# A change to a kernel

A Trainium2 kernel in raw Bass. Each change is traced through the code before it is run; then its result is given, and at the end why.

## The inputs

From the reference program:

~~~python
kernel_name = 'mk_flamingo_gated_d1_seqx_r8_8a1ce5'
~~~

The reference program's inputs, by name, type and shape:

~~~text
x: float32 [128, 64, 128]
ctx_1024: float32 [128, 64, 128]
g_xattn: float32 [1]
g_ffn: float32 [1]
L0_xattn_Wq: float32 [128, 128]
L0_xattn_Wk: float32 [128, 128]
L0_xattn_Wv: float32 [128, 128]
L0_xattn_Wp: float32 [128, 128]
L0_xattn_bp: float32 [128]
L0_ffn_gate_kernel: float32 [128, 8]
L0_ffn_w0_kernel: float32 [8, 128, 256]
L0_ffn_w1_kernel: float32 [8, 128, 256]
L0_ffn_wo_kernel: float32 [8, 256, 128]
~~~

## The kernel

This version passes the check below. Parts that the changes do not touch are left out, as marked.

~~~python
from contextlib import ExitStack
import concourse.bass as bass
from concourse import mybir
F32 = mybir.dt.float32
BF16 = mybir.dt.bfloat16
F32R = mybir.dt.float32r
U32 = mybir.dt.uint32
ALU = mybir.AluOpType
ACT = mybir.ActivationFunctionType
AX_X = mybir.AxisListType.X
P = 128
NB, S, D = 128, 64, 128
H, DH = 16, 8
NT = NB * S // P
PAIRS = H // 2
E, HID = 8, 256
ET = 2 * P
CAP = NT * P + ET
SPARE = E
ZROWS = E * CAP + SPARE * ET
ROW = D + 2
NET = 2 * NT * P // ET + E
NOWHERE = 2 * NT * P
EPS = 1e-5
SCALE = float(DH) ** -0.5
# ... lines 26 to 29 left out
class Tile:
    def __init__(self, unroll, turn, k):
        self.unroll, self.turn, self.k = unroll, turn, k
        self.val = k if turn is None else unroll * turn + k
    @property
    def lap(self):
        return self.k // self.unroll + (0 if self.turn is None else self.turn)
    def buf(self, n):
        return self.k % n
    def __add__(self, n):
        return Tile(self.unroll, self.turn, self.k + n)
class Pipeline:
    def __init__(self, tiles, behind, ahead, unroll, steady):
        self.tiles, self.unroll, self.steady = tiles, unroll, steady
        self.first, self.last = -ahead, tiles - 1 + behind
        self.turns = (tiles - ahead - steady) // unroll
    def at(self, step, off):
        turn, u = step
        if turn is None:
            return Tile(self.unroll, None, u + off) if 0 <= u + off < self.tiles else None
        return Tile(self.unroll, turn, self.steady + u + off)
    def run(self, eng, body):
        for t in range(self.first, self.steady):
            body((None, t))
        with eng.Fori(0, self.turns) as turn:
            for u in range(self.unroll):
# ... lines 56 to 62 stand in the diff
def wait_for(eng, sem, t, back=0, per=1, part=None):
    v = per * (t.val - back) + (per if part is None else part + 1)
    if isinstance(v, int) and v <= 0:
        return
    eng.wait_ge(sem, v)
def wait_slot(eng, sems, t, per, back=0):
    v = per * (t.lap + 1 - back // t.unroll)
    if isinstance(v, int) and v <= 0:
        return
    eng.wait_ge(sems[t.buf(t.unroll)], v)
def carry(eng):
    eng.nop(nofuse=True)
def flamingo_block(nc, A, out):
    with ExitStack() as ctx:
        def sb(name, shape, dt=F32):
            return ctx.enter_context(nc.sbuf_tensor(name, shape, dt))
        def ps(name, banks=1):
            return ctx.enter_context(nc.psum_tensor(name, [P, banks, 512] if banks > 1 else [P, 512], F32))
        def sem(name):
# ... lines 82 to 87 stand in the diff
        wT = sb("wT", [P, 4, D])
# ... lines 89 to 91 left out
        gcol = sb("gcol", [P, 2])
# ... lines 93 to 107 stand in the diff
        kvr = sb("kvr", [P, 2, 2 * D])
# ... lines 109 to 115 left out
        on = sb("on", [P, 2, D])
        oT = sb("oT", [P, 2, D])
        zp = sb("zp", [P, 4, 2, ROW])
# ... lines 119 to 137 stand in the diff
        psH = [ps("psH0", 2), ps("psH1", 2)]
        psX = ps("psX")
        psK = ps("psK")
        psO = ps("psO")
        psG = ps("psG")
        weights_in, experts_in, tiles_in = sem("weights_in"), sem("experts_in"), sem("tiles_in")
# ... lines 144 to 164 stand in the diff
        ntf = sb("ntf", [P, E])
# ... lines 166 to 184 left out
        count_ps, table_step, filled, e_const = sem("count_ps"), sem("table_step"), sem("filled"), sem("e_const")
# ... lines 186 to 189 left out
        lists, results = A["lists"], A["results"]
        x_d = A["x"].rearrange("b s d -> (b s) d").rearrange("(t p) d -> p t d", p=P)
        c_d = A["ctx_1024"].rearrange("b s d -> (b s) d").rearrange("(t p) d -> p t d", p=P)
        o_d = out.rearrange("b s d -> (b s) d").rearrange("(t p) d -> p t d", p=P)
        def one(ap, t):
            return ap[:, t.val, :] if isinstance(t.val, int) else ap[:, bass.ds(t.val, 1), :].squeeze(1)
# ... lines 196 to 207 left out
        with nc.Block() as block:
            @block.sync
            def _(sp):
                def load(t):
# ... lines 212 to 231 stand in the diff
                    sp.dma_start(wo[:, e, :, :], A["L0_ffn_wo_kernel"][e].rearrange("(k h) d -> h k d", k=2)).then_inc(experts_in, 16)
                sp.wait_ge(e_const, 5)
# ... lines 234 to 256 left out
                def combine_step(s):
                    if t := COMBINE.at(s, 0):
                        wait_for(sp, total_done, t, back=4)
                        carry(sp)
                        sp.dma_start(yy[:, t.buf(4), :, :, :].rearrange("p i j d -> p i (j d)"),
                                     r_d[:, bass.ds(t.val, 1), :, :].squeeze(1)).then_inc(y_in[t.buf(4)], 16)
                COMBINE.run(sp, combine_step)
            @block.tensor
# ... lines 265 to 270 stand in the diff
                pe.wait_ge(wT_sb, 2)
# ... lines 272 to 277 stand in the diff
                            if h == 0:
# ... lines 279 to 281 left out
                            for b in range(2):
                                for g in (2 * h, 2 * h + 1):
                                    r, c = slice(32 * g, 32 * g + 32), slice(b * S, (b + 1) * S)
                                    last = pe.matmul(psH[h][c, g % 2, 0:256], qT[r, t.buf(2), c], kmask[r, t.buf(2), :, c],
                                                     start=True, stop=False, skip_group_check=True)
                            last.then_inc(s_ps, 1)
                    def shift(h):
                        if t := ATTENTION.at(s, 1):
                            wait_for(pe, mx_done, t, per=2, part=h)
                            for g in (2 * h, 2 * h + 1):
                                last = pe.matmul(psH[h][:, g % 2, 0:256], minus[:, :],
# ... lines 293 to 295 left out
                    def turn(h):
                        if t := ATTENTION.at(s, 1):
                            wait_for(pe, exp_done, t, per=2, part=h)
                            for n in range(4):
                                o = 256 + n % 2 * P
                                last = pe.transpose(psH[h][:, n // 2, o:o + P], ex[:, t.buf(2), h, n * P:(n + 1) * P], ident[:, :])
                            last.then_inc(p_ps, 1)
# ... lines 303 to 309 stand in the diff
                            for b in range(2):
                                o = n % 4 * P + b * S
# ... lines 312 to 364 stand in the diff
                def experts_step(s):
                    if t := EXPERTS.at(s, 2):
                        wait_slot(pe, z_in, t, 16)
                        wait_for(pe, ez_sb, t, back=2)
                        for h in range(2):
                            last = pe.transpose(psZ[t.buf(2)][:, h * P:(h + 1) * P], zin[:, t.buf(8), h, 0:D], ident[:, :])
# ... lines 371 to 392 left out
            def _(act):
# ... lines 394 to 405 left out
                act.wait_ge(zero_ready, 3)
                def attention_step(s):
                    def exponentials(h):
# ... lines 409 to 426 stand in the diff
                        for b in range(2):
                            for c in range(2):
                                src = kvr[b * S:(b + 1) * S, t.buf(2), D:2 * D] \
# ... lines 430 to 436 stand in the diff
                        wait_for(act, xc_ps, t)
                        wait_for(act, kv_ps, t, back=2)
                        nc.scalar.copy(xcT[:, t.buf(2), :], psX[:, 0:2 * P]).then_inc(xc_sb, 1)
# ... lines 440 to 444 left out
                    if t := ATTENTION.at(s, -1):
                        wait_for(act, z_ps, t)
                        wait_for(act, lg_ps, t, back=2)
                        nc.scalar.copy(zTs[:, t.buf(2), :], psG[:, P:2 * P]).then_inc(z_sb, 1)
                    if t := ATTENTION.at(s, 3):
                        wait_for(act, q_ps, t)
# ... lines 451 to 459 stand in the diff
                    pad_list(act, e)
                def experts_step(s):
# ... lines 462 to 465 left out
                    if t := EXPERTS.at(s, 0):
                        wait_for(act, y_ps, t)
                        wait_slot(act, y_out, t, 32, back=8)
                        for h in range(2):
                            last = nc.scalar.activation(ys[:, t.buf(8), h, :], psY[t.buf(2)][:, h * D:(h + 1) * D], ACT.Copy,
                                                        scale=zin[:, t.buf(8), h, D + 1:D + 2])
                        last.then_inc(y_sb, 1)
                EXPERTS.run(act, experts_step)
                def combine_step(s):
                    if t := COMBINE.at(s, 0):
                        wait_for(act, total_done, t)
                        act.dma_start(o_c[:, bass.ds(t.val, 1), :, :].squeeze(1), xr_c[:, bass.ds(t.val, 1), :, :].squeeze(1)).then_inc(out_done, 16)
                COMBINE.run(act, combine_step)
                act.wait_ge(out_done, 16 * (NT // CHUNK))
# ... lines 480 to 497 stand in the diff
                            wait_for(dve, s_ps, t, per=2, part=h)
                            wait_for(dve, shift_ps, t, back=1, per=2, part=h)
# ... lines 500 to 507 stand in the diff
                        kv = psK[:, 0:2 * D].rearrange("p (a f) -> p a f", a=2)
                        cs = cosT[:, :].unsqueeze(1).broadcast_to([P, 2, D])
                        nc.vector.tensor_tensor(ropA[:, t.buf(2), :].rearrange("p (a f) -> p a f", a=2), kv, cs, ALU.mult)
                        swapped = psK[:, 0:2 * D].rearrange("p (a f o) -> p a f o", a=2, o=2)[:, :, :, ::-1]
                        sn = sinT[:, :].rearrange("p (f o) -> p f o", o=2).unsqueeze(1).broadcast_to([P, 2, D // 2, 2])
                        nc.vector.tensor_tensor(ropB[:, t.buf(2), :].rearrange("p (a f o) -> p a f o", a=2, o=2),
# ... lines 514 to 528 stand in the diff
                        o = psO[:, 0:PAIRS * VW].rearrange("p (h w) -> p h w", w=DH + 1)
                        nc.vector.reciprocal(rden[:, :], o[:, :, DH]).then_inc(rden_done, 1)
                        wait_for(dve, rden_done, t)
                        nc.vector.tensor_tensor(on[:, t.buf(2), :].rearrange("p (h w) -> p h w", w=DH), o[:, :, 0:DH],
                                                rden[:, :].unsqueeze(2).broadcast_to([P, H, DH]), ALU.mult).then_inc(on_done, 1)
                    if t := ATTENTION.at(s, 2):
                        wait_for(dve, kT_ps, t)
# ... lines 536 to 608 stand in the diff
                dve.wait_ge(table_step, 1)
                nc.vector.tensor_tensor(padrow[:, :], cnt[:, :], base[:, :], ALU.add).then_inc(table_step, 1)
# ... lines 611 to 630 left out
                dve.wait_ge(table_step, 11)
# ... lines 632 to 637 stand in the diff
                        wait_for(dve, b_ps, t, back=2)
                        nc.vector.tensor_copy(wcur[:, t.buf(2), :, :], w01[:, bass.ds(e, 1), :, :].squeeze(1)).then_inc(w_done, 1)
# ... lines 640 to 658 left out
            def _(pool):
                nc.gpsimd.memset(ident[:, :], 0.0).then_inc(ident_ready, 1)
                pool.wait_ge(ident_ready, 1)
# ... lines 662 to 668 stand in the diff
                pool.wait_ge(bias_ready, 1)
                nc.gpsimd.iota(iot[:, :], pattern=[[1, E]], base=0, channel_multiplier=0,
                               allow_small_or_imprecise_dtypes=True).then_inc(route_ready, 1)
# ... lines 672 to 684 left out
                nc.gpsimd.iota(pad[:, :, D:D + 1].bitcast(U32), pattern=[[0, 2], [0, 1]], base=NOWHERE, channel_multiplier=0).then_inc(e_const, 1)
                def attention_step(s):
# ... lines 687 to 739 stand in the diff
                        wait_for(pool, y_sb, t)
                        carry(pool)
# ... lines 742 to 758 left out
def kernel(**inputs):
# ... lines 760 to 765 left out
    for name, a in [(n, inputs[n]) for n in _INS] + list(shape_constants().items()):
        a = _np.ascontiguousarray(a)
        arrays[f"in_{name}_dram"] = a
        args[name] = nc.dram_tensor(f"in_{name}_dram", a.shape, _mybir.dt.from_np(a.dtype), kind="ExternalInput").ap()
    args["lists"] = nc.dram_tensor("lists", (ZROWS, ROW), F32, kind="Internal").ap()
    args["results"] = nc.dram_tensor("results", (2 * NT * P, D), F32, kind="Internal").ap()
# ... lines 772 to 775 left out
~~~

## The check

Each version is built for the chip and then run in the instruction-level simulator with its race detector on. The run must end, and the outputs must be finite and agree with the reference within bounds. A version can fail by a data race, a semaphore race, a deadlock, NaN or inf, wrong values, a read of memory that it has not written, or a refusal by the build. The simulator fills memory that was never written with NaN and refuses most reads of bytes that still belong to an earlier tile.

## Change 1, to the kernel above

~~~diff
--- before.py
+++ after.py
@@ -56,7 +56,7 @@
                 body((turn, u))
         for t in range(self.steady + self.unroll * self.turns, self.last + 1):
             body((None, t))
-ATTENTION = Pipeline(NT, behind=4, ahead=4, unroll=4, steady=9)
+ATTENTION = Pipeline(NT, behind=5, ahead=3, unroll=4, steady=9)
 EXPERTS = Pipeline(NET, behind=1, ahead=2, unroll=8, steady=10)
 CHUNK = 4
 COMBINE = Pipeline(NT // CHUNK, behind=0, ahead=0, unroll=4, steady=4)
@@ -82,6 +82,9 @@
             return ctx.enter_context(nc.semaphore(name))
         xres = sb("xres", [P, NT, D])
         cring = sb("cring", [P, 4, D])
+        xring = sb("xring", [P, 4, D])
+        xb = sb("xb", [P, 4, D])
+        x1r = sb("x1r", [P, 4, D])
         ident = sb("ident", [P, P])
         minus = sb("minus", [P, P], F32R)
         wnat = sb("wnat", [P, 4, D])
@@ -93,15 +96,18 @@
         tg = sb("tg", [P, 2])
         bp = sb("bp", [P, D])
         bpg = sb("bpg", [P, D])
-        mhalf = sb("mhalf", [P, 2])
-        gatew = sb("gatew", [P, D])
+        mhalf = sb("mhalf", [P, 4])
+        gatew = sb("gatew", [P, E])
+        gatec = sb("gatec", [P, E])
+        mean_of = sb("mean_of", [P, P])
+        wst, wmv = sb("wst", [P, 6]), sb("wmv", [P, 2])
         w01 = sb("w01", [P, E, 2, HID])
         wo = sb("wo", [P, E, 2, D])
         st1, st2 = sb("st1", [P, 2, 6]), sb("st2", [P, 2, 6])
-        mv1, mv2 = sb("mv1", [P, 4, 2]), sb("mv2", [P, 2, 2])
-        ve1, ve2 = sb("ve1", [P, 4]), sb("ve2", [P, 2, 1])
-        rs1, rs2 = sb("rs1", [P, 4]), sb("rs2", [P, 2, 1])
-        xn = sb("xn", [P, 2, D])
+        mv = sb("mv", [P, 2, 4, 2])
+        ve = sb("ve", [P, 2, 4])
+        rs = sb("rs", [P, 2, 4])
+        nmr = sb("nmr", [P, 2, 2])
         xcT = sb("xcT", [P, 2, 2 * D])
         ropA = sb("ropA", [P, 2, 2 * D])
         ropB = sb("ropB", [P, 2, 2 * D])
@@ -119,19 +125,19 @@
         zTs = sb("zTs", [P, 2, D])
         top = sb("top", [P, 4, 8])
         idx = sb("idx", [P, 4, 8], U32)
-        idf = sb("idf", [P, 2, 2, 2])
-        gap = sb("gap", [P, 2, 2])
-        egap = sb("egap", [P, 2, 2])
-        den2 = sb("den2", [P, 2])
-        rden2 = sb("rden2", [P, 2])
+        idf = sb("idf", [P, 4, 2])
+        gap = sb("gap", [P, 4])
+        gaps = sb("gaps", [P, 4])
+        egap = sb("egap", [P, 4])
+        den2 = sb("den2", [P, 4])
         iot = sb("iot", [P, E])
         base = sb("base", [P, E])
-        oh = sb("oh", [P, 2, 2, 2, E])
-        chosen = sb("chosen", [P, 2, 2, E], BF16)
-        before = sb("before", [P, 2, 2, E], BF16)
-        place = sb("place", [P, 2, E])
-        hit = sb("hit", [P, 2, 2, E])
-        dest = sb("dest", [P, 2, 2, 2], U32)
+        oh = sb("oh", [P, 4, 2, E])
+        chosen = sb("chosen", [P, 4, E], BF16)
+        before = sb("before", [P, 4, E], BF16)
+        place = sb("place", [P, 4, E])
+        hit = sb("hit", [P, 4, 2, E])
+        dest = sb("dest", [P, 4, 2], U32)
         tokid = sb("tokid", [P, NT, 2], U32)
         lower = sb("lower", [P, P], BF16)
         allone = sb("allone", [P, P], BF16)
@@ -144,21 +150,22 @@
         ident_ready, zero_ready, ones_ready = sem("ident_ready"), sem("zero_ready"), sem("ones_ready")
         minus_ready = sem("minus_ready")
         wT_ps, wT_sb, tanh_ready, bias_ready = sem("wT_ps"), sem("wT_sb"), sem("tanh_ready"), sem("bias_ready")
-        st1_done, mv1_done, ve1_done, rs1_done = sem("st1_done"), sem("mv1_done"), sem("ve1_done"), sem("rs1_done")
-        xn_done, xb_done, xc_ps, xc_sb = sem("xn_done"), sem("xb_done"), sem("xc_ps"), sem("xc_sb")
+        st1_done, mv1_done, ve_done, rs_done, nm_done = sem("st1_done"), sem("mv1_done"), sem("ve_done"), sem("rs_done"), sem("nm_done")
+        xb_done, xc_ps, xc_sb = sem("xb_done"), sem("xc_ps"), sem("xc_sb")
         q_ps, kv_ps, q_sb, rope_done = sem("q_ps"), sem("kv_ps"), sem("q_sb"), sem("rope_done")
         v9_done, kT_ps, k_sb = sem("v9_done"), sem("kT_ps"), sem("k_sb")
         s_ps, mx_done, shift_ps, exp_done = sem("s_ps"), sem("mx_done"), sem("shift_ps"), sem("exp_done")
         p_ps, p_sb, pv_ps, rden_done, on_done = sem("p_ps"), sem("p_sb"), sem("pv_ps"), sem("rden_done"), sem("on_done")
         oT_ps, oT_sb, attn_ps, x1_done = sem("oT_ps"), sem("oT_sb"), sem("attn_ps"), sem("x1_done")
-        st2_done, mv2_done, ve2_done, rs2_done = sem("st2_done"), sem("mv2_done"), sem("ve2_done"), sem("rs2_done")
+        st2_done, mv2_done, wq_step, gate_ps, gate_ready, wo_ready = sem("st2_done"), sem("mv2_done"), sem("wq_step"), sem("gate_ps"), sem("gate_ready"), sem("wo_ready")
         zn_done, z_ps, z_sb, lg_ps, lg_sb = sem("zn_done"), sem("z_ps"), sem("z_sb"), sem("lg_ps"), sem("lg_sb")
-        kvr_done, z2_done, top_done, idf_done = sem("kvr_done"), sem("z2_done"), sem("top_done"), sem("idf_done")
-        oh_done, gap_done, egap_done, chosen_done = sem("oh_done"), sem("gap_done"), sem("egap_done"), sem("chosen_done")
-        before_done, place_ps, den2_done, rden2_done = sem("before_done"), sem("place_ps"), sem("den2_done"), sem("rden2_done")
+        kvr_done, top_done, idf_done = sem("kvr_done"), sem("top_done"), sem("idf_done")
+        oh_done, gap_done, gaps_done, egap_done, chosen_done = sem("oh_done"), sem("gap_done"), sem("gaps_done"), sem("egap_done"), sem("chosen_done")
+        before_done, place_ps, den2_done = sem("before_done"), sem("place_ps"), sem("den2_done")
         weight_done, place_done, hit_done, dest_done = sem("weight_done"), sem("place_done"), sem("hit_done"), sem("dest_done")
         tok_done, route_ready, pad_ready, spare_out = sem("tok_done"), sem("route_ready"), sem("pad_ready"), sem("spare_out")
         row_out = [sem(f"row_out{i}") for i in range(4)]
+        x1_out = [sem(f"x1_out{i}") for i in range(4)]
         pad = sb("pad", [P, 2, ROW])
         cnt = sb("cnt", [P, E])
         ntu = sb("ntu", [P, 2, E], U32)
@@ -212,20 +219,27 @@
                     wait_for(sp, tiles_in, t, back=1, per=32)
                     carry(sp)
                     wait_for(sp, xc_ps, t, back=4)
+                    wait_for(sp, xb_done, t, back=4)
                     carry(sp)
-                    sp.dma_start(one(xres, t), one(x_d, t)).then_inc(tiles_in, 16)
+                    sp.dma_start(xring[:, t.buf(4), :], one(x_d, t)).then_inc(tiles_in, 16)
                     sp.dma_start(cring[:, t.buf(4), :], one(c_d, t)).then_inc(tiles_in, 16)
+                def keep(t):
+                    wait_for(sp, x1_done, t)
+                    carry(sp)
+                    sp.dma_start(one(xres, t), x1r[:, t.buf(4), :]).then_inc(x1_out[t.buf(4)], 16)
                 load(Tile(4, None, 0))
                 for n, w in enumerate(("L0_xattn_Wq", "L0_xattn_Wk", "L0_xattn_Wv", "L0_xattn_Wp")):
                     sp.dma_start(wnat[:, n, :], A[w]).then_inc(weights_in, 16)
                 load(Tile(4, None, 1))
-                sp.wait_ge(zero_ready, 3)
-                sp.dma_start(gatew[:, 0:E], A["L0_ffn_gate_kernel"]).then_inc(weights_in, 16)
-                for t in range(2, 4):
+                sp.dma_start(gatew[:, :], A["L0_ffn_gate_kernel"]).then_inc(weights_in, 16)
+                for t in range(2, 8):
                     load(Tile(4, None, t))
-                with sp.Fori(1, NT // 4) as turn:
+                with sp.Fori(2, NT // 4) as turn:
                     for u in range(4):
                         load(Tile(4, turn, u))
+                        keep(Tile(4, turn, u - 8))
+                for t in range(NT - 8, NT):
+                    keep(Tile(4, None, t))
                 sp.dma_start(w01[:, :, 0, :], A["L0_ffn_w0_kernel"].rearrange("e d h -> d e h")).then_inc(experts_in, 16)
                 sp.dma_start(w01[:, :, 1, :], A["L0_ffn_w1_kernel"].rearrange("e d h -> d e h")).then_inc(experts_in, 16)
                 for e in range(E):
@@ -265,6 +279,7 @@
             def _(pe):
                 pe.wait_ge(weights_in, 16 * 11)
                 pe.wait_ge(ident_ready, 2)
+                pe.wait_ge(wq_step, 3)
                 for n in range(4):
                     last = pe.transpose(psH[0][:, 0, n * D:(n + 1) * D], wnat[:, n, :], ident[:, :])
                 last.then_inc(wT_ps, 1)
@@ -272,6 +287,8 @@
                 pe.wait_ge(ones_ready, 1)
                 pe.wait_ge(minus_ready, 1)
                 pe.wait_ge(route_ready, 5)
+                pe.matmul(psG[:, 0:E], mean_of[:, :], gatew[:, :], start=True, stop=True).then_inc(gate_ps, 1)
+                pe.wait_ge(gate_ready, 1)
                 def attention_step(s):
                     def scores(h):
                         if t := ATTENTION.at(s, 1):
@@ -303,7 +320,7 @@
                     scores(0)
                     scores(1)
                     if t := ATTENTION.at(s, 0):
-                        wait_for(pe, v9_done, t, per=4)
+                        wait_for(pe, v9_done, t)
                         wait_for(pe, x1_done, t, back=1)
                         wait_for(pe, p_sb, t, per=2, part=1)
                         for n in range(PAIRS):
@@ -312,53 +329,51 @@
                                 last = pe.matmul(psO[b * S:(b + 1) * S, n * VW:n * VW + VPAD], pT[:, t.buf(2), n // 4, o:o + S],
                                                  v9[:, t.buf(4), b, n * VW:n * VW + VPAD], start=True, stop=True)
                         last.then_inc(pv_ps, 1)
-                    if (t := ATTENTION.at(s, -2)) and t.buf(2):
-                        q = t.buf(4) // 2
+                    if (t := ATTENTION.at(s, -2)) and t.buf(4) == 3:
                         wait_for(pe, chosen_done, t)
-                        wait_for(pe, before_done, t)
+                        wait_for(pe, before_done, t, back=1)
                         wait_for(pe, lg_sb, t)
-                        pe.matmul(psG[:, 384:384 + 2 * E], lower[:, :], chosen[:, q, :, :], start=True, stop=False)
-                        pe.matmul(psG[:, 384:384 + 2 * E], allone[:, :], before[:, q, :, :], start=False, stop=True).then_inc(place_ps, 2)
+                        pe.matmul(psG[:, 384:384 + 4 * E], lower[:, :], chosen[:, :, :], start=True, stop=False)
+                        pe.matmul(psG[:, 384:384 + 4 * E], allone[:, :], before[:, :, :], start=False, stop=True).then_inc(place_ps, 4)
                     shift(0)
                     if t := ATTENTION.at(s, 2):
                         wait_for(pe, kvr_done, t)
                         pe.transpose(psK[:, 256:384], kvr[:, t.buf(2), 0:D], ident[:, :]).then_inc(kT_ps, 1)
                     shift(1)
                     if t := ATTENTION.at(s, 3):
-                        wait_for(pe, xn_done, t)
                         wait_for(pe, tiles_in, t, per=32)
                         wait_for(pe, q_sb, t, back=1)
-                        pe.transpose(psX[:, 0:P], xn[:, t.buf(2), :], ident[:, :])
+                        pe.transpose(psX[:, 0:P], xring[:, t.buf(4), :], ident[:, :])
                         pe.transpose(psX[:, P:2 * P], cring[:, t.buf(4), :], ident[:, :]).then_inc(xc_ps, 1)
                     if t := ATTENTION.at(s, 0):
                         wait_for(pe, on_done, t)
                         pe.transpose(psO[:, 256:384], on[:, t.buf(2), :], ident[:, :]).then_inc(oT_ps, 1)
                     turn(0)
-                    if t := ATTENTION.at(s, 3):
-                        wait_for(pe, xc_sb, t)
-                        pe.matmul(psX[:, 2 * P:3 * P], wT[:, 0, :], xcT[:, t.buf(2), 0:P], start=True, stop=True).then_inc(q_ps, 1)
                     if t := ATTENTION.at(s, -1):
-                        wait_for(pe, zn_done, t)
+                        wait_for(pe, x1_done, t)
                         wait_for(pe, lg_sb, t, back=1)
-                        if (n := ATTENTION.at(s, -2)) and n.buf(2):
+                        if (n := ATTENTION.at(s, -2)) and n.buf(4) == 3:
                             wait_for(pe, place_done, n)
-                        pe.transpose(psG[:, P:2 * P], zp[:, t.buf(4), 0, 0:D], ident[:, :]).then_inc(z_ps, 1)
+                        pe.transpose(psG[:, P:2 * P], x1r[:, t.buf(4), :], ident[:, :]).then_inc(z_ps, 1)
                     if t := ATTENTION.at(s, 0):
                         wait_for(pe, oT_sb, t)
                         pe.matmul(psO[:, 384:512], oT[:, t.buf(2), :], wT[:, 3, :], start=True, stop=True).then_inc(attn_ps, 1)
                     turn(1)
+                    if t := ATTENTION.at(s, -1):
+                        wait_for(pe, z_sb, t)
+                        pe.matmul(psG[:, 256:256 + E], zTs[:, t.buf(2), :], gatec[:, :], start=True, stop=True).then_inc(lg_ps, 1)
                     if t := ATTENTION.at(s, 3):
+                        wait_for(pe, xc_sb, t)
+                        pe.matmul(psX[:, 2 * P:3 * P], wT[:, 0, :], xcT[:, t.buf(2), 0:P], start=True, stop=True).then_inc(q_ps, 1)
                         wait_for(pe, k_sb, t, back=1)
                         pe.matmul(psK[:, 0:2 * D], xcT[:, t.buf(2), P:2 * P], wT[:, 1:3, :], start=True, stop=True).then_inc(kv_ps, 1)
-                    if t := ATTENTION.at(s, -1):
-                        wait_for(pe, z_sb, t)
-                        pe.matmul(psG[:, 256:384], zTs[:, t.buf(2), :], gatew[:, :], start=True, stop=True).then_inc(lg_ps, 1)
                 ATTENTION.run(pe, attention_step)
                 pe.wait_ge(before_done, NT)
                 for n in (place_done, lg_sb, x1_done):
                     pe.wait_ge(n, NT)
-                pe.matmul(psG[:, 0:E], allone[:, :], before[:, 0, 0, :], start=True, stop=True).then_inc(count_ps, 1)
+                pe.matmul(psG[:, 0:E], allone[:, :], before[:, 0, :], start=True, stop=True).then_inc(count_ps, 1)
                 pe.wait_ge(experts_in, 16 * (2 + E))
+                pe.wait_ge(wo_ready, 1)
                 pe.wait_ge(table_step, 12)
                 for n, per in ((exp_done, 2), (p_sb, 2), (q_sb, 1), (k_sb, 1), (oT_sb, 1)):
                     pe.wait_ge(n, per * NT)
@@ -409,18 +424,26 @@
                         if t := ATTENTION.at(s, 1):
                             wait_for(act, shift_ps, t, per=2, part=h)
                             wait_for(act, p_ps, t, back=2, per=2)
+                            wait_for(act, rs_done, t + (0 if t.buf(2) else 1))
                             nc.scalar.activation(ex[:, t.buf(2), h, :].rearrange("p (g c) -> p g c", g=2), psH[h][:, :, 0:256],
-                                                 ACT.Exp, scale=SCALE).then_inc(exp_done, 1)
+                                                 ACT.Exp, scale=rs[:, t.buf(4) // 2, t.buf(2):t.buf(2) + 1]).then_inc(exp_done, 1)
                     def probabilities(h):
                         if t := ATTENTION.at(s, 1):
                             wait_for(act, p_ps, t, per=2, part=h)
                             wait_for(act, pv_ps, t, back=2)
                             nc.scalar.copy(pT[:, t.buf(2), h, :].rearrange("p (g c) -> p g c", g=2),
                                            psH[h][:, :, 256:512]).then_inc(p_sb, 1)
-                    if (t := ATTENTION.at(s, -2)) and t.buf(2):
-                        wait_for(act, gap_done, t)
+                    if (t := ATTENTION.at(s, -2)) and t.buf(4) == 3:
+                        wait_for(act, gaps_done, t)
                         wait_for(act, weight_done, t, back=4)
-                        nc.scalar.activation(egap[:, t.buf(4) // 2, :], gap[:, t.buf(4) // 2, :], ACT.Exp).then_inc(egap_done, 2)
+                        nc.scalar.activation(egap[:, :], gaps[:, :], ACT.Exp).then_inc(egap_done, 4)
+                    if t := ATTENTION.at(s, -4):
+                        o = t + (0 if t.buf(2) else 1)
+                        wait_for(act, nm_done, o)
+                        wait_slot(act, row_out, t, 32, back=4)
+                        nc.scalar.activation(zp[:, t.buf(4), :, 0:D], x1r[:, t.buf(4), :].unsqueeze(1).broadcast_to([P, 2, D]), ACT.Identity,
+                                             scale=rs[:, t.buf(4) // 2, 2 + t.buf(2):3 + t.buf(2)],
+                                             bias=nmr[:, t.buf(4) // 2, t.buf(2):t.buf(2) + 1]).then_inc(zn_done, 1)
                     if t := ATTENTION.at(s, 1):
                         wait_for(act, kvr_done, t)
                         wait_for(act, pv_ps, t, back=4)
@@ -430,7 +453,8 @@
                                     .rearrange("p (n c w) -> p n c w", c=2, w=DH)[:, :, c, :]
                                 dst = v9[c * S:(c + 1) * S, t.buf(4), b, 0:PAIRS * VW] \
                                     .rearrange("p (n c w) -> p n c w", c=2, w=DH + 1)[:, :, c, 0:DH]
-                                nc.scalar.copy(dst, src).then_inc(v9_done, 1)
+                                last = nc.scalar.copy(dst, src)
+                        last.then_inc(v9_done, 1)
                     exponentials(0)
                     exponentials(1)
                     if t := ATTENTION.at(s, 3):
@@ -451,9 +475,10 @@
                         wait_for(act, s_ps, t, back=2, per=2)
                         nc.scalar.copy(qT[:, t.buf(2), :], psX[:, 2 * P:3 * P]).then_inc(q_sb, 1)
                     probabilities(1)
-                    if t := ATTENTION.at(s, -1):
-                        nc.scalar.copy(zp[:, t.buf(4), 1, 0:D], zp[:, t.buf(4), 0, 0:D]).then_inc(z2_done, 1)
                 ATTENTION.run(act, attention_step)
+                act.wait_ge(experts_in, 16 * (2 + E))
+                every = wo[:, :, :, :].rearrange("p e k d -> p (e k d)")
+                nc.scalar.activation(every, every, ACT.Copy, scale=tg[:, 1:2]).then_inc(wo_ready, 1)
                 nc.scalar.activation(warm[:, :], tg[:, 0:1], ACT.Silu).then_inc(warm_done, 1)
                 act.wait_ge(table_step, 2)
                 for e in range(1, E, 2):
@@ -480,18 +505,25 @@
             @block.vector
             def _(dve):
                 nc.vector.memset(v9[:, :, :, :], 0.0).then_inc(zero_ready, 1)
-                nc.vector.memset(gatew[:, :], 0.0).then_inc(zero_ready, 1)
+                nc.vector.memset(mean_of[:, :], 1.0 / D).then_inc(zero_ready, 1)
                 nc.vector.memset(mhalf[:, :], -0.5).then_inc(zero_ready, 1)
                 dve.wait_ge(zero_ready, 3)
                 ones = v9[:, :, :, 0:PAIRS * VW].rearrange("p u b (n w) -> p (u b) n w", w=VW)
                 nc.vector.memset(ones[0:S, :, :, DH], 1.0)
                 nc.vector.memset(ones[S:P, :, :, VW - 1], 1.0).then_inc(ones_ready, 1)
                 dve.wait_ge(weights_in, 16 * 11)
+                nc.vector.bn_stats(wst[:, :], wnat[:, 0, :]).then_inc(wq_step, 1)
+                dve.wait_ge(wq_step, 1)
+                nc.vector.bn_aggr(wmv[:, :], wst[:, :]).then_inc(wq_step, 1)
+                dve.wait_ge(wq_step, 2)
+                nc.vector.tensor_scalar(wnat[:, 0, :], wnat[:, 0, :], wmv[:, 0:1], SCALE, ALU.subtract, ALU.mult).then_inc(wq_step, 1)
                 dve.wait_ge(tanh_ready, 1)
                 nc.vector.tensor_scalar(bpg[:, :], bp[:, :], tg[:, 0:1], None, ALU.mult).then_inc(bias_ready, 1)
                 dve.wait_ge(ident_ready, 2)
                 nc.vector.tensor_scalar(minus[:, :], ident[:, :], -1.0, None, ALU.mult).then_inc(minus_ready, 1)
                 dve.wait_ge(route_ready, 5)
+                dve.wait_ge(gate_ps, 1)
+                nc.vector.tensor_tensor(gatec[:, :], gatew[:, :], psG[:, 0:E], ALU.subtract).then_inc(gate_ready, 1)
                 def attention_step(s):
                     def maxima(h):
                         if t := ATTENTION.at(s, 1):
@@ -500,8 +532,7 @@
                             nc.vector.tensor_reduce(mx[:, 8 * h:8 * h + 8].rearrange("p (g n) -> p g n", g=2),
                                                     psH[h][:, :, 0:256].rearrange("p g (n k) -> p g n k", k=S),
                                                     AX_X, ALU.max).then_inc(mx_done, 1)
-                    pair = t if (t := ATTENTION.at(s, -2)) and t.buf(2) else None
-                    choice = t if (t := ATTENTION.at(s, -1)) and t.buf(2) else None
+                    batch = t if (t := ATTENTION.at(s, -2)) and t.buf(4) == 3 else None
                     if t := ATTENTION.at(s, 2):
                         wait_for(dve, kv_ps, t)
                         wait_for(dve, kvr_done, t, back=2)
@@ -514,15 +545,10 @@
                                                 swapped, sn, ALU.mult).then_inc(rope_done, 1)
                     maxima(0)
                     maxima(1)
-                    if t := ATTENTION.at(s, 3):
-                        wait_for(dve, rs1_done, t)
-                        wait_for(dve, xc_ps, t, back=2)
-                        nc.vector.tensor_scalar(xn[:, t.buf(2), :], one(xres, t), mv1[:, t.buf(4), 0:1],
-                                                rs1[:, t.buf(4):t.buf(4) + 1], ALU.subtract, ALU.mult).then_inc(xn_done, 1)
-                    if t := pair:
+                    if t := batch:
                         wait_for(dve, place_ps, t)
-                        nc.vector.tensor_tensor(place[:, :, :], psG[:, 384:384 + 2 * E].rearrange("p (u e) -> p u e", u=2),
-                                                base[:, :].unsqueeze(1).broadcast_to([P, 2, E]), ALU.add).then_inc(place_done, 2)
+                        nc.vector.tensor_tensor(place[:, :, :], psG[:, 384:384 + 4 * E].rearrange("p (u e) -> p u e", u=4),
+                                                base[:, :].unsqueeze(1).broadcast_to([P, 4, E]), ALU.add).then_inc(place_done, 4)
                     if t := ATTENTION.at(s, 0):
                         wait_for(dve, pv_ps, t)
                         wait_for(dve, oT_ps, t, back=2)
@@ -536,73 +562,66 @@
                         wait_for(dve, s_ps, t, back=2, per=2)
                         nc.vector.tensor_tensor(kmask[:, t.buf(2), :, :], psK[:, 256:384].unsqueeze(1).broadcast_to([P, 4, D]),
                                                 hmask[:, :].unsqueeze(2).broadcast_to([P, 4, D]), ALU.mult).then_inc(k_sb, 1)
-                    if t := ATTENTION.at(s, -1):
-                        wait_for(dve, rs2_done, t)
-                        wait_slot(dve, row_out, t, 32, back=4)
-                        nc.vector.tensor_scalar(zp[:, t.buf(4), 0, 0:D], one(xres, t), mv2[:, t.buf(2), 0:1],
-                                                rs2[:, t.buf(2), :], ALU.subtract, ALU.mult).then_inc(zn_done, 1)
-                    if t := pair:
-                        q, r = t.buf(4) // 2, slice(t.buf(4) - 1, t.buf(4) + 1)
+                    if t := batch:
                         wait_for(dve, egap_done, t)
-                        nc.vector.tensor_scalar(den2[:, :], egap[:, q, :], 1.0, None, ALU.add).then_inc(den2_done, 2)
+                        nc.vector.tensor_scalar(den2[:, :], egap[:, :], 1.0, None, ALU.add).then_inc(den2_done, 4)
                         wait_for(dve, place_done, t)
-                        nc.vector.tensor_tensor(hit[:, :, :, :], oh[:, q, :, :, :],
-                                                place[:, :, :].unsqueeze(2).broadcast_to([P, 2, 2, E]), ALU.mult).then_inc(hit_done, 2)
+                        nc.vector.tensor_tensor(hit[:, :, :, :], oh[:, :, :, :],
+                                                place[:, :, :].unsqueeze(2).broadcast_to([P, 4, 2, E]), ALU.mult).then_inc(hit_done, 4)
                         wait_for(dve, den2_done, t)
-                        nc.vector.reciprocal(rden2[:, :], den2[:, :]).then_inc(rden2_done, 2)
-                    if t := pair:
+                        for i in (3, 2, 1, 0):
+                            wait_slot(dve, row_out, t + -i, 32, back=4)
+                        nc.vector.reciprocal(zp[:, :, 0, D + 1], den2[:, :]).then_inc(weight_done, 2)
                         wait_for(dve, hit_done, t)
-                        for i in (1, 0):
-                            wait_slot(dve, row_out, t + -i, 32, back=4)
                         with nc.allow_low_precision(reason="a row's number: whole and below 2**24"):
-                            nc.vector.tensor_reduce(dest[:, q, :, :], hit[:, :, :, :], AX_X, ALU.add).then_inc(dest_done, 2)
-                        wait_for(dve, rden2_done, t)
-                        nc.vector.tensor_scalar(zp[:, r, 0, D + 1], rden2[:, :], tg[:, 1:2], None, ALU.mult).then_inc(weight_done, 1)
-                        nc.vector.scalar_tensor_tensor(out=zp[:, r, 1, D + 1], in0=rden2[:, :], scalar=tg[:, 1:2],
-                                                       in1=egap[:, q, :], op0=ALU.mult, op1=ALU.mult).then_inc(weight_done, 1)
-                    if (u := ATTENTION.at(s, 4)) and not u.buf(2):
+                            nc.vector.tensor_reduce(dest[:, :, :], hit[:, :, :, :], AX_X, ALU.add).then_inc(dest_done, 4)
+                        wait_for(dve, weight_done, t, back=2)
+                        nc.vector.tensor_tensor(zp[:, :, 1, D + 1], zp[:, :, 0, D + 1], egap[:, :], ALU.mult).then_inc(weight_done, 2)
+                    if (t := ATTENTION.at(s, -1)) and t.buf(2):
+                        b = t.buf(4) // 2
+                        wait_for(dve, rs_done, t, back=-4)
+                        wait_for(dve, zn_done, t, back=4)
+                        nc.vector.scalar_tensor_tensor(out=nmr[:, b, :], in0=mv[:, b, 2:4, 0], scalar=-1.0,
+                                                       in1=rs[:, b, 2:4], op0=ALU.mult, op1=ALU.mult).then_inc(nm_done, 2)
+                    if (u := ATTENTION.at(s, 3)) and not u.buf(2):
                         wait_for(dve, tiles_in, u + 1, per=32)
                         wait_for(dve, mv1_done, u, back=1)
                         for t in (u, u + 1):
-                            carry(dve)
-                            nc.vector.bn_stats(st1[:, t.buf(2), :], one(xres, t)).then_inc(st1_done, 1)
+                            nc.vector.bn_stats(st1[:, t.buf(2), :], xring[:, t.buf(4), :]).then_inc(st1_done, 1)
                     if t := ATTENTION.at(s, 0):
                         wait_for(dve, attn_ps, t)
                         wait_for(dve, xb_done, t)
-                        nc.vector.tensor_tensor(one(xres, t), psO[:, 384:512], one(xres, t), ALU.add).then_inc(x1_done, 1)
-                    if (u := ATTENTION.at(s, 4)) and not u.buf(2):
+                        wait_for(dve, zn_done, t, back=4)
+                        wait_slot(dve, x1_out, t, 16, back=4)
+                        nc.vector.tensor_tensor(x1r[:, t.buf(4), :], psO[:, 384:512], xb[:, t.buf(4), :], ALU.add).then_inc(x1_done, 1)
+                    if (u := ATTENTION.at(s, 3)) and not u.buf(2):
                         for t in (u, u + 1):
                             wait_for(dve, st1_done, t)
-                            carry(dve)
-                            nc.vector.bn_aggr(mv1[:, t.buf(4), :], st1[:, t.buf(2), :]).then_inc(mv1_done, 1)
+                            wait_for(dve, rs_done, t + (0 if t.buf(2) else 1), back=4)
+                            nc.vector.bn_aggr(mv[:, t.buf(4) // 2, t.buf(2), :], st1[:, t.buf(2), :]).then_inc(mv1_done, 1)
                     if t := ATTENTION.at(s, 0):
                         wait_for(dve, x1_done, t)
-                        carry(dve)
-                        nc.vector.bn_stats(st2[:, t.buf(2), :], one(xres, t)).then_inc(st2_done, 1)
+                        nc.vector.bn_stats(st2[:, t.buf(2), :], x1r[:, t.buf(4), :]).then_inc(st2_done, 1)
                     if t := ATTENTION.at(s, -1):
                         wait_for(dve, lg_ps, t)
-                        carry(dve)
                         nc.vector.max(top[:, t.buf(4), :], psG[:, 256:256 + E]).then_inc(top_done, 1)
                     if t := ATTENTION.at(s, 0):
                         wait_for(dve, st2_done, t)
-                        carry(dve)
-                        nc.vector.bn_aggr(mv2[:, t.buf(2), :], st2[:, t.buf(2), :]).then_inc(mv2_done, 1)
+                        nc.vector.bn_aggr(mv[:, t.buf(4) // 2, 2 + t.buf(2), :], st2[:, t.buf(2), :]).then_inc(mv2_done, 1)
                     if t := ATTENTION.at(s, -1):
                         wait_for(dve, top_done, t)
-                        carry(dve)
                         nc.vector.max_index(idx[:, t.buf(4), :], top[:, t.buf(4), :], psG[:, 256:256 + E]).then_inc(lg_sb, 1)
-                    if t := choice:
-                        q, r = t.buf(4) // 2, slice(t.buf(4) - 1, t.buf(4) + 1)
-                        wait_for(dve, egap_done, t, back=4)
-                        nc.vector.tensor_tensor(gap[:, q, :], top[:, r, 1], top[:, r, 0], ALU.subtract).then_inc(gap_done, 2)
+                    if (t := ATTENTION.at(s, -1)) and t.buf(4) == 3:
+                        wait_for(dve, gaps_done, t, back=4)
+                        nc.vector.tensor_tensor(gap[:, :], top[:, :, 1], top[:, :, 0], ALU.subtract).then_inc(gap_done, 4)
                         wait_for(dve, lg_sb, t)
-                        nc.vector.tensor_copy(idf[:, q, :, :], idx[:, r, 0:2]).then_inc(idf_done, 2)
+                        nc.vector.tensor_copy(idf[:, :, :], idx[:, :, 0:2]).then_inc(idf_done, 4)
                         wait_for(dve, idf_done, t)
-                        nc.vector.tensor_tensor(oh[:, q, :, :, :], iot[:, :].unsqueeze(1).unsqueeze(1).broadcast_to([P, 2, 2, E]),
-                                                idf[:, q, :, :].unsqueeze(3).broadcast_to([P, 2, 2, E]), ALU.is_equal).then_inc(oh_done, 2)
+                        nc.vector.tensor_tensor(oh[:, :, :, :], iot[:, :].unsqueeze(1).unsqueeze(1).broadcast_to([P, 4, 2, E]),
+                                                idf[:, :, :].unsqueeze(3).broadcast_to([P, 4, 2, E]), ALU.is_equal).then_inc(oh_done, 4)
                         wait_for(dve, oh_done, t)
-                        wait_for(dve, place_ps, t, back=4)
-                        nc.vector.tensor_tensor(chosen[:, q, :, :], oh[:, q, :, 0, :], oh[:, q, :, 1, :], ALU.add).then_inc(chosen_done, 2)
+                        wait_for(dve, before_done, t, back=4)
+                        nc.vector.tensor_tensor(chosen[:, :, :], oh[:, :, 0, :], oh[:, :, 1, :], ALU.add).then_inc(chosen_done, 4)
                 ATTENTION.run(dve, attention_step)
                 dve.wait_ge(count_ps, 1)
                 nc.vector.tensor_copy(cnt[:, :], psG[:, 0:E]).then_inc(table_step, 1)
@@ -632,6 +651,8 @@
                 nc.vector.tensor_tensor(table[:, 1, :], tfl[:, 1, :], first_row[:, :], ALU.add).then_inc(table_step, 1)
                 dve.wait_ge(table_step, 12)
                 dve.wait_ge(experts_in, 16 * (2 + E))
+                for n in x1_out:
+                    dve.wait_ge(n, 16 * (NT // 4))
                 def experts_step(s):
                     if t := EXPERTS.at(s, 2):
                         e = expert(dve, t)
@@ -662,7 +683,7 @@
                 nc.gpsimd.affine_select(out=ident[:, :], in_=ident[:, :], compare_op=ALU.not_equal, fill=1.0, base=0,
                                         pattern=[[-1, P]], channel_multiplier=1).then_inc(ident_ready, 1)
                 nc.gpsimd.memset(allone[:, :], 1.0).then_inc(route_ready, 1)
-                nc.gpsimd.memset(before[:, :, :, :], 0.0).then_inc(route_ready, 1)
+                nc.gpsimd.memset(before[:, :, :], 0.0).then_inc(route_ready, 1)
                 pool.wait_ge(route_ready, 2)
                 pool.wait_ge(zero_ready, 3)
                 pool.wait_ge(ones_ready, 1)
@@ -687,53 +708,56 @@
                     if t := ATTENTION.at(s, 2):
                         wait_for(pool, rope_done, t)
                         wait_for(pool, kT_ps, t, back=2)
-                        wait_for(pool, v9_done, t, back=2, per=4)
+                        wait_for(pool, v9_done, t, back=2)
                         nc.gpsimd.tensor_tensor(kvr[:, t.buf(2), :], ropA[:, t.buf(2), :], ropB[:, t.buf(2), :],
                                                 ALU.add).then_inc(kvr_done, 1)
-                    if t := ATTENTION.at(s, -4):
-                        pair = t + (0 if t.buf(2) else 1)
-                        wait_for(pool, dest_done, pair)
-                        wait_for(pool, weight_done, pair)
-                        wait_for(pool, tok_done, pair)
-                        wait_for(pool, z2_done, t)
+                    if (t := ATTENTION.at(s, -2)) and t.buf(4) == 3:
+                        src = tokid[:, t.val - 3:t.val + 1, :] if isinstance(t.val, int) else tokid[:, bass.ds(t.val - 3, 4), :]
+                        for i in (3, 2, 1, 0):
+                            wait_slot(pool, row_out, t + -i, 32, back=4)
+                        carry(pool)
+                        nc.gpsimd.tensor_copy(zp[:, :, :, D].bitcast(U32), src).then_inc(tok_done, 4)
+                        wait_for(pool, place_ps, t)
+                        wait_for(pool, before_done, t, back=1)
+                        nc.gpsimd.tensor_tensor(before[:, 0, :], before[:, 3, :], chosen[:, 3, :], ALU.add).then_inc(before_done, 1)
+                    if t := ATTENTION.at(s, 3):
+                        wait_for(pool, tiles_in, t, per=32)
+                        wait_for(pool, x1_done, t, back=4)
+                        nc.gpsimd.tensor_tensor(xb[:, t.buf(4), :], xring[:, t.buf(4), :], bpg[:, :], ALU.add).then_inc(xb_done, 1)
+                    if t := ATTENTION.at(s, -5):
+                        end = t + (3 - t.buf(4))
+                        wait_for(pool, dest_done, end)
+                        wait_for(pool, weight_done, end)
+                        wait_for(pool, tok_done, end)
+                        wait_for(pool, zn_done, t)
                         carry(pool)
                         for j in range(2):
                             nc.gpsimd.indirect_dma_start(
-                                lists, bass.IndirectOffsetOnAxis(ap=dest[:, t.buf(4) // 2, t.buf(2), j:j + 1], axis=0),
+                                lists, bass.IndirectOffsetOnAxis(ap=dest[:, t.buf(4), j:j + 1], axis=0),
                                 zp[:, t.buf(4), j, :], None).then_inc(row_out[t.buf(4)], 16)
-                    if t := ATTENTION.at(s, 3):
-                        wait_for(pool, xn_done, t)
-                        nc.gpsimd.tensor_tensor(one(xres, t), one(xres, t), bpg[:, :], ALU.add).then_inc(xb_done, 1)
-                    if (t := ATTENTION.at(s, -2)) and t.buf(2):
-                        r = slice(t.buf(4) - 1, t.buf(4) + 1)
-                        src = tokid[:, t.val - 1:t.val + 1, :] if isinstance(t.val, int) else tokid[:, bass.ds(t.val - 1, 2), :]
-                        for i in (1, 0):
-                            wait_slot(pool, row_out, t + -i, 32, back=4)
-                        carry(pool)
-                        nc.gpsimd.tensor_copy(zp[:, r, :, D].bitcast(U32), src).then_inc(tok_done, 2)
-                    if (t := ATTENTION.at(s, 4)) and not t.buf(2):
-                        r = slice(t.buf(4), t.buf(4) + 2)
-                        wait_for(pool, mv1_done, t + 1)
-                        wait_for(pool, xn_done, t, back=3)
-                        carry(pool)
-                        nc.gpsimd.tensor_scalar(ve1[:, r], mv1[:, r, 1], EPS, None, ALU.add).then_inc(ve1_done, 2)
-                        wait_for(pool, ve1_done, t + 1)
-                        nc.gpsimd.tensor_tensor(rs1[:, r], ve1[:, r], mhalf[:, :], ALU.pow).then_inc(rs1_done, 2)
-                    if t := ATTENTION.at(s, 0):
-                        wait_for(pool, mv2_done, t)
-                        carry(pool)
-                        nc.gpsimd.tensor_scalar(ve2[:, t.buf(2), :], mv2[:, t.buf(2), 1:2], EPS, None, ALU.add).then_inc(ve2_done, 1)
-                        wait_for(pool, ve2_done, t)
-                        wait_for(pool, zn_done, t, back=2)
-                        nc.gpsimd.tensor_tensor(rs2[:, t.buf(2), :], ve2[:, t.buf(2), :], mhalf[:, 0:1], ALU.pow).then_inc(rs2_done, 1)
-                    if (t := ATTENTION.at(s, -1)) and t.buf(2):
-                        q = t.buf(4) // 2
+                    t, u = ATTENTION.at(s, 0), ATTENTION.at(s, 3)
+                    if (t and t.buf(2)) or (u and not u.buf(2)):
+                        b = t.buf(4) // 2 if t else u.buf(4) // 2
+                        r = slice(0 if u else 2, 4 if t else 2)
+                        if u:
+                            wait_for(pool, mv1_done, u + 1)
+                            wait_for(pool, exp_done, u + 1, back=4, per=2)
+                        if t:
+                            wait_for(pool, mv2_done, t)
+                            wait_for(pool, zn_done, t, back=4)
+                        nc.gpsimd.tensor_scalar(ve[:, b, r], mv[:, b, r, 1], EPS, None, ALU.add).then_inc(ve_done, 2)
+                        wait_for(pool, ve_done, u + 1 if u else t, back=0 if u else -4)
+                        nc.gpsimd.tensor_tensor(rs[:, b, r], ve[:, b, r], mhalf[:, r], ALU.pow).then_inc(rs_done, 2)
+                    if (t := ATTENTION.at(s, -1)) and t.buf(4) == 3:
+                        wait_for(pool, gap_done, t)
+                        wait_for(pool, egap_done, t, back=4)
+                        wait_for(pool, rs_done, t, back=-4)
+                        nc.gpsimd.tensor_tensor(gaps[:, :].rearrange("p (b i) -> p b i", b=2), gap[:, :].rearrange("p (b i) -> p b i", b=2),
+                                                rs[:, :, 2:4], ALU.mult).then_inc(gaps_done, 4)
                         wait_for(pool, chosen_done, t)
-                        wait_for(pool, before_done, t, back=2)
-                        nc.gpsimd.tensor_tensor(before[:, q, 1, :], before[:, q, 0, :], chosen[:, q, 0, :], ALU.add).then_inc(before_done, 1)
-                        wait_for(pool, before_done, t, back=1)
-                        wait_for(pool, place_ps, t, back=2)
-                        nc.gpsimd.tensor_tensor(before[:, 1 - q, 0, :], before[:, q, 1, :], chosen[:, q, 1, :], ALU.add).then_inc(before_done, 1)
+                        for i in range(3):
+                            wait_for(pool, before_done, t, back=4 - i)
+                            nc.gpsimd.tensor_tensor(before[:, i + 1, :], before[:, i, :], chosen[:, i, :], ALU.add).then_inc(before_done, 1)
                 ATTENTION.run(pool, attention_step)
                 def experts_step(s):
                     if t := EXPERTS.at(s, -1):
~~~

### Trace

1. Hunks in order.
- ATTENTION becomes behind=5, ahead=3.
- New four-slot rings: `xring`, `xb`, `x1r`.
- `mv`, `ve` and `rs` merge both norms, and `nmr` is added. `gatec`, `mean_of`, `wst` and `wmv` are added, and `xn` goes.
- Routing buffers become four tiles wide, and semaphores are renamed to match.
- SP: `load` fills `xring`, and `keep` stores `x1r` into `xres`.
- PE: mean matmul in psG, routing matmuls over 4*E columns, raw `xring` transposed, `x1r` transposed.
- ACT: exp scale from `rs`, `zp` written by Identity, `wo` scaled by the gate.
- DVE: Wq centred, `st1` from `xring`, x1 into `x1r`, batches of four.
- Pool: `xb`, joint `ve`/`rs`, `gaps`, `before`, and the scatter at offset -5.

2. Loop geometry. NT = 64, so turns = (64-3-9)//4 = 13, exactly. The steps are -3..8, then 9..60, then 61..68. At the last turn (12), u=3 and offset 3 give 48+15 = 63. The smallest k inside the loop is 9-5 = 4. Slots and laps come from k with period 4, so every tile is visited once.

3. Do the joint `rs_done` counts fit? Pool fires on each odd step: -3 (u=0) gives 2, -1 gives 4, 1 (u=4, t=1) gives 6, and in general s+5. Exp of tile t waits for t+1 with t odd, which for the pair u, u+1 is u+2; step u-3 yields exactly that. `wait_for(dve, rs_done, t, back=-4)` asks t+5, reached at step t. Steps 61 and 63 give 66 and 68. The indices agree too: t=1 and u=4 both give b=0, and t=3 and u=6 both give b=1. `mhalf[:, r]` has four columns for r=0:4.

4. Are `mv` and `rs` overwritten too early? The `mv` write for u waits for rs_done >= u-2, the count belonging to pair u-4, u-3. The `rs` rewrite waits for exp through tile u-3 and zn through tile t-4. The `mv2` write of tile 4 at step 4 follows the nmr of step 2, which waited for rs_done 6. These stay ordered.

5. `x1r` slot t. Its old readers are zn (`zn_done` back=4), the SP store (`wait_slot(dve, x1_out, t, 16, back=4)`, value 16*lap), and the PE transpose, whose completion DVE knows through lg_ps of t-4. keep(t-4) stands behind load(t+4), which needs xc_ps(t) and xb_done(t), both from step t-3. No cycle forms at DVE step t.

6. Routing batch, t=3. `before` waits for values 0, 1 and 2 in its three adds. The place matmul waits for before_done 3, then Pool adds the fourth. `chosen` is rewritten only after before_done >= t-3, which itself followed place_ps. weight_done runs 2 then 4, and the second product waits for t-1 = 2. The scatter of tile 0 at step 5 waits for dest_done 4, produced by DVE in step 5 from egap and place_ps. Those need nothing from that scatter. Its slots were freed by row_out issued at step T+1 or before.

7. Arithmetic. `wnat[:, 0, :]` is [out, in], since it is transposed before use, so `bn_stats` along the free axis centres over the contracted dimension. SCALE is folded in, and the per-token rs lies on the partitions of psH. The gate is centred over partitions by `mean_of`. The gap is multiplied by rs afterwards, and a positive scale keeps the ranking. The values look right. For legality, `tensor_scalar` mixes a pointer scalar with an immediate, the ACT scale is [P,1], and psG columns 384..415 lie within the bank. Pool touches only SBUF.

8. `xring` slot reuse. Who reads slot t.buf(4) before `load(t)` rewrites it? There are three readers: the PE transpose `xring[:, t.buf(4), :]` (xc_ps), Pool's `xb` add (xb_done), and DVE's `nc.vector.bn_stats(st1[:, t.buf(2), :], xring[:, t.buf(4), :])` (st1_done). `load(t)` waits for `tiles_in` back=1, `xc_ps` back=4 and `xb_done` back=4. It waits for neither st1_done nor mv1_done. The old code read `xres`, which had no slot reuse, so this hazard is new.

9. Is st1 implied some other way? First trip: load(4) waits for tiles_in 128, xc_ps 1 and xb_done 1. PE step -3 transposes tile 0 after gate_ready, tiles_in 32 and a q_sb wait that is skipped. Pool step -3 adds tile 0 after tiles_in 32. DVE's bn_stats of tile 0 waits for tiles_in 64 and comes after gate_ready. Neither PE nor Pool waits for anything DVE does at or after that instruction. The DMA into slot 0 and the DVE read of slot 0 therefore have no edge between them.

10. Middle trip, S=9: u=12, and load(16) rewrites slot 0. PE before xc_ps(12) has waited for mx_done of tile 10, which DVE raises in `maxima(1)` of step 9. The bn_stats of tiles 12 and 13 comes later in DVE's step 9, after the `on`, `kmask` and batch parts. PE's other printed waits (among them v9_done, p_sb and x1_done back=1, kvr_done, q_sb back=1) concern DVE work no later than rope or maxima of step 9. Lines 279 to 281 are left out; they belong to scores of tile 10, which must come before maxima of tile 10, so they cannot stand on the later bn_stats without a cycle.

11. The Pool route, same trip. The `xb` of tile 12 waits for rope_done of tile 11, tiles_in, and x1_done of tile 8. The only Pool wait for mv1_done stands in the rs block, after `xb` in the same step. It thus covers load(17), whose xb_done comes from step 10, but not load(16). SP's preceding keep(7) waits for x1_done of tile 7, also too old. Odd tiles are covered; every even tile is not.

12. Could the duration of a DMA save it? The load is issued as soon as xc_ps and xb_done arrive, and DVE may still be held by egap_done. A DMA's usual latency is not an ordering; the Trainium skill's DMA page says the ordering an author has is the completion semaphore, and DVE's read must be signalled the same way to SP.

13. Remaining places. `cring` has only the PE reader. `xb` is rewritten after x1_done back=4, its only reader. The `wo` scaling waits for experts_in and is guarded by wo_ready. The experts wait for every x1_out before `xres` is used.

14. Weighing. Counts, geometry, values and operands close. The one open place is the write-after-read on `xring` for even tiles, load(t) against bn_stats of t-4, already at load(4). It is a missing edge on every schedule, though a detector that judged only real overlap in time could miss it. The forecast is a data race report on `xring`.

Verdict before the run: it fails with a data race (chance of passing: 30 in 100).

### Result

The version failed with a data race.

~~~text
RaceCondition: Single-core race (core 0)
WRITE(xring) without proper synchronization with prior op READ(xring) which is DVE instruction #12, but this WRITE is only synchronized with DVE instructions through #11. The current op is SDMA packets on HWDGE queue of SP (qSPDynamicHW) engines 0,1,2,3,4,5,6,7,8,9,10,11,12,13,14,15 (#13 on engine 0).
Prior Instruction I-3853 : DVE BNStats wait:S[tiles_in]>=64 out=[dt.float32@st1_set:[[12, 128], [1, 6]]] in=[dt.float32@xring_set:[[512, 128], [1, 128]]]  update:S[st1_done]++1
Current Instruction I-81 :  SP DMACopy out=[dt.float32@xring_set:[[512, 128], [1, 128]]] in=[dt.float32@in_x_dram_set+65536:[[128, 128], [1, 128]]] queue=qSPDynamicHW mode=Copy oob_is_err=True cce_op=AluOpType.bypass single_packet=False ant_dge_precooked=True  update:S[tiles_in]+=16
~~~

## Trying a fix

Steps 8 to 11 found it. DVE instruction #12, I-3853, is the `bn_stats` read of an `xring` slot after `tiles_in` reaches 64; I-81 is SP's rewriting DMA, ordered only through DVE #11. `load` must also wait for `st1_done` of the tile four back.

~~~diff
--- before.py
+++ after.py
@@ -221,4 +221,5 @@
                     wait_for(sp, xc_ps, t, back=4)
                     wait_for(sp, xb_done, t, back=4)
+                    wait_for(sp, st1_done, t, back=4)
                     carry(sp)
                     sp.dma_start(xring[:, t.buf(4), :], one(x_d, t)).then_inc(tiles_in, 16)
~~~

`st1_done` rises once per tile in order, so a count of t-3 proves that tile t-4 was read before its slot is rewritten. The read of an even tile needs `tiles_in` only through tile t-3, whose load precedes load(t), and `keep` of the needed older tiles stands earlier in SP's order. No cycle appears. The main risk is a second race or a value error that this first report hid. Chance of passing: 79 in 100.

The patched version passed the check.

The pass confirms that the `st1_done` wait closes the reported race and that no second fault the check can see lay behind it; the patched version was not run on a chip. It cures the fault and keeps the whole change. What it gives up is a refill that runs ahead of DVE's read. For odd tiles the wait repeats an order that step 11 derives through `mv1_done`, so it is needed for even tiles.

## Why change 1 failed

The deciding rule, that engines run independently and are ordered only through semaphores, is the Trainium skill's (the big-picture page). The old kernel loaded x into `xres`, whose slots are not refilled by a later load, so the same `bn_stats` needed no such wait. A chip is exposed too: if DVE lags, the statistics of tile 0 can be taken from tile 4's data. How often that happens was not run.

The trace in hindsight. Steps 8 and 9 decided it: three readers of the slot, two waits, and the first reuse, load(4) against the `bn_stats` of tile 0, which is the pair that was reported. Step 9's claim that SP's knowledge of DVE ends before that read holds. Step 11's split of even and odd tiles holds by the code: load(17) is covered through `mv1_done`, load(16) is not. As only load(4) was reported, the later even tiles rest on the code. Step 10 touched left-out lines 279 to 281, but argued from a cycle and did not guess their content. Step 14's doubt, whether the detector would see a missing edge, is settled for this pair. Step 5's list of the old readers of an `x1r` slot is incomplete: DVE's own `bn_stats` into `st2` reads it too. That does no harm, since DVE waits for `st2_done` of that tile in the same step, before it comes to rewrite the slot.

To carry over. When a load moves from a buffer with a place of its own for every tile to a small ring, list every engine that reads the ring and check that the refill waits, directly or through a traced chain, for each one's completion, beginning with the first reuse.
